# A change to a kernel

A Trainium2 kernel in raw Bass. Each change is traced through the code before it is run; then its result is given, and at the end why.

## The inputs

From the reference program:

~~~python
kernel_name = 'mk_prb_d2_jaxref_r8_11c064'
~~~

The reference program's inputs, by name, type and shape:

~~~text
L0_attn_h: float32 [4, 256, 256]
L0_attn_Wq_c: float32 [256, 64]
L0_attn_Wq_up: float32 [64, 2048]
L0_attn_Wk: float32 [256, 128]
L0_attn_Wv: float32 [256, 128]
L0_attn_W_comp: float32 [4096, 128]
L0_attn_q_norm_w: float32 [128]
L0_attn_k_norm_w: float32 [128]
L0_attn_sink: float32 [16]
L0_attn_Wg: float32 [4, 512, 256]
L0_attn_Wo: float32 [1024, 256]
L0_ffn_sw1: float32 [2, 256, 176]
L0_ffn_sb1: float32 [2, 176]
L0_ffn_sw2: float32 [2, 176, 256]
L0_ffn_sb2: float32 [2, 256]
L0_ffn_rw1: float32 [32, 256, 176]
L0_ffn_rb1: float32 [32, 176]
L0_ffn_rw2: float32 [32, 176, 256]
L0_ffn_rb2: float32 [32, 256]
L0_ffn_router_w: float32 [256, 32]
L0_ffn_router_b: float32 [32]
L1_attn_Wq: float32 [256, 256]
L1_attn_bq: float32 [256]
L1_attn_Wk: float32 [128, 256]
L1_attn_bk: float32 [128]
L1_attn_Wv: float32 [128, 256]
L1_attn_bv: float32 [128]
L1_attn_Wo: float32 [256, 256]
L1_attn_bo: float32 [256]
L1_attn_rand_matrix: float32 [8, 16]
L1_ffn_gate_kernel: float32 [256, 8]
L1_ffn_wi_0: float32 [8, 256, 256]
L1_ffn_wi_1: float32 [8, 256, 256]
L1_ffn_wo: float32 [8, 256, 256]
~~~

## The kernel

This version passes the check below. Parts that the changes do not touch are left out, as marked.

~~~python
from contextlib import ExitStack
import numpy as np
import concourse.bass as bass
from concourse import mybir
F32 = mybir.dt.float32
BF16 = mybir.dt.bfloat16
I32 = mybir.dt.int32
U32 = mybir.dt.uint32
ALU = mybir.AluOpType
ACT = mybir.ActivationFunctionType
AX = mybir.AxisListType.X
P = 128
B, S, HID = 4, 256, 256
# ... lines 14 to 69 left out
def build(nc, a, out):
    ctx = ExitStack()
    sb = lambda name, cols, dt=F32, rows=P: ctx.enter_context(nc.sbuf_tensor(name, [rows, cols], dt))
    sem = lambda name: ctx.enter_context(nc.semaphore(name))
    v3 = lambda ap, n: ap.rearrange("p (a b) -> p a b", a=n)
    with ctx:
# ... lines 76 to 87 left out
        TA = sb("tiles", 3072)
# ... lines 89 to 100 left out
        BEFORE = sb("before", P)
# ... lines 102 to 155 left out
        KRAW, KTMP = TA[:, 0:NT * D], TA[:, NT * D:2 * NT * D]
        o2 = 2 * NT * K0 * E0
        B1 = WC[0:E0 + NSH, o2:o2 + DH]
        KWR = TA[0:NB * B, 2816:2816 + D]
        LOGIT = WC[:, o2 + DH + D:o2 + DH + D + NT * E0]
        CUM = WC[:, o2 + DH + D + NT * E0:o2 + DH + D + 2 * NT * E0]
        CKR = TA[0:NB * B, 2560:2560 + 2 * D]
# ... lines 163 to 262 left out
        YG = [cut1(K0 * HID) for _ in range(TPB)]
        QTB = [cut1(4 * P) for _ in range(2)]
        PTB = [cut1(4 * P) for _ in range(2)]
        AOB = [cut1(4 * P) for _ in range(2)]
# ... lines 267 to 291 left out
        def attention_step(eng, step, g, section, only=None):
# ... lines 293 to 312 left out
        def query_rotate(pool, g, j):
# ... lines 314 to 319 left out
            for half in range(2):
                q3 = v3(QB[j], H)[:, half * HH:(half + 1) * HH, :]
                x1, x2 = q3[:, :, 0:HR], q3[:, :, HR:ROPE]
                room = SW2[:, :] if ahead(g) else TA[:, half * 4 * HH * HR:(half + 1) * 4 * HH * HR]
# ... lines 324 to 493 left out
        def query_squares(dve, st, g, j):
# ... lines 495 to 499 left out
            room = SW1 if ahead(g) else TA
# ... lines 501 to 624 left out
        shA = v3(TA[:, 0:NSH * HF], NSH)
        shB = v3(TA[:, NSH * HF:2 * NSH * HF], NSH)
        wgT = [TA[:, 2 * NSH * HF + i * HID:2 * NSH * HF + (i + 1) * HID] for i in range(2)]
        kraw3 = v3(KRAW, NT)
        with nc.Block() as block:
            @block.sync
            def _(sp):
# ... lines 632 to 690 left out
            @block.gpsimd
            def _(pool):
                st = Steps(pool, pool1)
                nc.gpsimd.memset(ZERO[:, :], 0.0).then_inc(zero_set, 1)
                pool.wait_ge(zero_set, 1)
                nc.gpsimd.memset(MHALF[:, :], -0.5).then_inc(const_set, 1)
                pool.wait_ge(const_set, 1)
                nc.gpsimd.memset(ONESB[:, :], 1.0).then_inc(const_set, 1)
                pool.wait_ge(const_set, 2)
                nc.gpsimd.memset(TA[32:64, NSH * HF:2 * NSH * HF], 1.0).then_inc(const_set, 1)
                pool.wait_ge(const_set, 3)
                nc.gpsimd.memset(QCT[:, NT * P:], 0.0).then_inc(const_set, 1)
                pool.wait_ge(const_set, 4)
                layernorm_pool(pool, 1, range(NT))
                def scatter(t0, t1):
                    for t in range(t0, t1):
                        for k in range(K0):
                            nc.gpsimd.indirect_dma_start(
                                xs0, bass.IndirectOffsetOnAxis(ap=SLOT[:, t * K0 + k:t * K0 + k + 1], axis=0),
                                xn3[:, t, :], None).then_inc(scat0, 16)
                pool.wait_ge(slots_ok, 1)
                pool.wait_ge(zero_done, 16 * (NT0Z // 4))
                scatter(0, NT)
                pool.wait_ge(css, 1)
                nc.gpsimd.tensor_scalar(CM[0:NB * B, 1:2], CM[0:NB * B, 0:1], 1.0 / D, RMS_EPS, ALU.mult, ALU.add).then_inc(kvp, 1)
                pool.wait_ge(kvp, 1)
                nc.gpsimd.tensor_tensor(CM[0:NB * B, 2:3], CM[0:NB * B, 1:2], MHALF[0:NB * B, 0:1], ALU.pow).then_inc(crr, 1)
                pool.wait_ge(kss, 1)
                nc.gpsimd.tensor_scalar(RR[:, 0:NT], SSQ[:, 0:NT], 1.0 / D, RMS_EPS, ALU.mult, ALU.add).then_inc(kvp, 1)
                pool.wait_ge(kvp, 2)
                nc.gpsimd.tensor_tensor(RR[:, NT:2 * NT], RR[:, 0:NT], MHALF[:, 0:NT], ALU.pow).then_inc(krr, 1)
                pool.wait_ge(qc_sb, 2)
                for g in (-1, 0):
                    attention_step(pool, attention_pool, g, (0, 0), only=-1)
            @block.scalar
            def _(act):
                for t in range(NT):
                    act.wait_ge(xt_ps, t + 1)
                    nc.scalar.activation(xnT3[:, :, t * P:(t + 1) * P], v3(ps[t % 2][:, 0:HID], KC), ACT.Copy).then_inc(xt_sb, 1)
                act.wait_ge(b1_ps, 1)
                nc.scalar.activation(B1A[:, :], ps[3][:, 0:E0 + NSH], ACT.Copy).then_inc(b1_sb, 1)
                nc.scalar.activation(B1B[:, :], ps[3][0:DHB, 64:64 + E0 + NSH], ACT.Copy).then_inc(b1_sb, 1)
                act.wait_ge(b1_sb, 2)
                act.wait_ge(const_set, 4)
                def shared_relu(i):
                    hf, s, c = i // 4, i // 2 % 2, i % 2
                    act.wait_ge(sh_ps, i + 1)
                    if hf and not s and not c:
                        act.wait_ge(so_ps, NT // 2)
                    if c == 0:
                        nc.scalar.activation(shA[:, s, :], ps[4 + i % 2][:, :], ACT.Relu,
                                             bias=B1A[:, E0 + s:E0 + s + 1]).then_inc(sh_sb, 1)
                    else:
                        nc.scalar.activation(shB[0:DHB, s, :], ps[4 + i % 2][0:DHB, :], ACT.Relu,
                                             bias=B1B[:, E0 + s:E0 + s + 1]).then_inc(sh_sb, 1)
                for i in range(4):
                    shared_relu(i)
                act.wait_ge(gates_sub, 1)
                nc.scalar.activation(GATE[:, :], GATE[:, :], ACT.Exp).then_inc(gates_exp, 1)
                for i in range(4, 8):
                    shared_relu(i)
                for n in range(2):
                    act.wait_ge(qc_ps, n + 1)
                    nc.scalar.activation(QCT[:, n * 512:(n + 1) * 512], ps[4 + n][0:QC, :], ACT.Copy).then_inc(qc_sb, 1)
                act.wait_ge(v2_ps, 1)
                nc.scalar.activation(V2A[0:WIN, :], ps[3][0:WIN, :], ACT.Copy).then_inc(v2_sb, 1)
                act.wait_ge(slots_ok, 2)
                def take_folded(h):
                    act.wait_ge(wf_ps, h + 1)
                    nc.scalar.activation(wc3[:, h, :], ps[6 + h % 2][:, 0:HID], ACT.Copy).then_inc(wf_sb, 1)
                for h in range(H):
                    act.wait_ge(wt_ps, h + 1)
                    nc.scalar.activation(wgT[h % 2], ps[4 + h % 2][:, 0:HID], ACT.Copy).then_inc(wt_sb, 1)
                    if h >= 1:
                        take_folded(h - 1)
                take_folded(H - 1)
                act.wait_ge(scat0, 16 * NT * K0)
                for g in (-1, 0):
                    attention_step(act, attention_act, g, (0, 0), only=-1)
            @block.vector
            def _(dve):
# ... lines 772 to 843 left out
            @block.tensor
            def _(pe):
# ... lines 846 to 960 left out
        def expert_parts(before, ntile, xs, ys, loads, scattered, n_scattered, stages):
# ... lines 962 to 969 left out
            xt = [TA[:, i * HID:(i + 1) * HID] for i in range(4)]
            xT = [TA[:, (4 + i) * HID:(5 + i) * HID] for i in range(2)]
            hs = [TA[:, (6 + i) * HID:(7 + i) * HID] for i in range(2)]
            hT = [TA[:, (8 + i) * HID:(9 + i) * HID] for i in range(2)]
            yt = [TA[:, (10 + i) * HID:(11 + i) * HID] for i in range(2)]
# ... lines 975 to 1012 left out
                    if on(0):
                        if not early(g, 4):
                            await_tiles(sp, xT_ps, g - 3)
                        sp.dma_start(xt[q], xs[bass.ds(g * P, P), :]).then_inc(ld[q], 16)
                run(sp, step)
            def tensor(pe):
                for s, n in loads:
                    pe.wait_ge(s, n)
                def step(g, q, rounds, on, expert):
                    if on(0):
                        await_dma(pe, ld, q, rounds(4, 0) * 16 + 16)
                        for k in range(KC):
                            ins = nc.tensor.transpose(ps[q % 2][:, k * P:(k + 1) * P], xt[q][:, k * P:(k + 1) * P], IDN[:, :])
                        ins.then_inc(xT_ps, 1)
                    if on(1):
                        await_tiles(pe, xT_sb, g)
                        stages["up"](expert(1), ps[2 + (q + 1) % 2], xT[(q + 1) % 2]).then_inc(h_ps, 1)
                    if on(2):
                        await_tiles(pe, h_sb, g - 1)
                        stages["turn"](ps[4 + q % 2], hs[q % 2]).then_inc(hT_ps, 1)
                    if on(3):
                        await_tiles(pe, hT_sb, g - 2)
                        if not early(g, 5):
                            await_tiles(pe, y_sb, g - 4)
                        stages["down"](expert(3), ps[6 + (q + 1) % 2], hT[(q + 1) % 2]).then_inc(y_ps, 1)
                run(pe, step, mybir.EngineType.PE, (1, 3))
            def scalar(act, ahead_of=None):
                def step(g, q, rounds, on, expert):
                    if on(0):
                        await_tiles(act, xT_ps, g + 1)
                        if not early(g, 2):
                            await_tiles(act, h_ps, g - 1)
                        nc.scalar.activation(xT[q % 2], ps[q % 2][:, 0:HID], ACT.Copy).then_inc(xT_sb, 1)
                    if stages["act_mid"] and on(1):
                        await_tiles(act, h_ps, g)
                        if not early(g, 3):
                            await_tiles(act, hT_ps, g - 2)
                        stages["act_mid"](ps[2 + (q + 1) % 2], hs[(q + 1) % 2]).then_inc(mid, 1)
                    if on(2):
                        await_tiles(act, hT_ps, g - 1)
                        if not early(g, 4):
                            await_tiles(act, y_ps, g - 3)
                        stages["act_turn"](expert(2), ps[4 + q % 2], hT[q % 2], hT_sb)
                    if on(3):
                        if not stages["dve_mid"]:
                            await_tiles(act, y_ps, g - 2)
                            if not early(g, 5):
                                await_dma(act, stq, (q + 1) % 2, rounds(2, 3) * 16)
                            nc.scalar.activation(yt[(q + 1) % 2], ps[6 + (q + 1) % 2][:, 0:HID], ACT.Copy).then_inc(y_sb, 1)
                        await_tiles(act, y_sb, g - 2)
                        act.dma_start(ys[bass.ds((g - 3) * P, P), :], yt[(q + 1) % 2]).then_inc(stq[(q + 1) % 2], 16)
                run(act, step, mybir.EngineType.Activation, (2,) if stages["bias"] else (), ahead_of)
            def vector(dve, ahead_of=None):
                def step(g, q, rounds, on, expert):
                    if on(1):
                        await_tiles(dve, h_ps, g)
                        if not early(g, 3):
                            await_tiles(dve, hT_ps, g - 2)
                        stages["dve_mid"](ps[2 + (q + 1) % 2], hs[(q + 1) % 2]).then_inc(h_sb, 1)
                    if on(3):
                        await_tiles(dve, y_ps, g - 2)
                        if not early(g, 5):
                            await_dma(dve, stq, (q + 1) % 2, rounds(2, 3) * 16)
                        nc.vector.tensor_copy(yt[(q + 1) % 2], ps[6 + (q + 1) % 2][:, 0:HID]).then_inc(y_sb, 1)
                run(dve, step, ahead_of=ahead_of)
            return sync, tensor, scalar, vector
        def up0(e, bank, xt):
            w = rw3[:, bass.ds(e, 1), :]
            for k in range(KC):
                ins = nc.tensor.matmul(bank[:, 0:DH], xt[:, k * P:(k + 1) * P], w[:, 0, k * DH:(k + 1) * DH],
                                       start=(k == 0), stop=(k == KC - 1))
            return ins
        def turn0(bank, h):
            nc.tensor.transpose(bank[:, 0:P], h[:, 0:P], IDN[:, :])
            return nc.tensor.transpose(bank[0:DHB, P:2 * P], h[:, P:DH], IDN[:, :])
        def act_turn0(e, bank, hT, done):
            nc.scalar.activation(hT[:, 0:P], bank[:, 0:P], ACT.Relu, bias=B1A[:, bass.ds(e, 1)])
            nc.scalar.activation(hT[0:DHB, P:2 * P], bank[0:DHB, P:2 * P], ACT.Relu, bias=B1B[:, bass.ds(e, 1)]).then_inc(done, 1)
        def down0(e, bank, hT):
            w = rw3[:, bass.ds(e, 1), :]
# ... lines 1093 to 1104 stand in the diff
        with nc.Block() as block:
            @block.sync
            def _(sp):
# ... lines 1108 to 1113 stand in the diff
            def _(pe):
# ... lines 1115 to 1120 stand in the diff
                for g in (0, 1):
                    query_squares(dve, dve_steps(dve, 0), g, g)
                def norms(g):
                    if g in (NT0 - 2, NT0 - 1):
                        query_norm(dve, (NT0 - 2, NT0 - 1).index(g), (NT0 - 2, NT0 - 1).index(g))
                parts0[3](dve, norms)
        def turn_tokens(pe, t):
            pe.wait_ge(xn_ok, NT + t + 1)
            wait(pe, x1t_sb, t - 1)
            for k in range(KC):
                ins = nc.tensor.transpose(ps[t % 2][:, k * P:(k + 1) * P], xn3[:, t, k * P:(k + 1) * P], IDN[:, :])
            ins.then_inc(x1t_ps, 1)
        def logits(pe, t):
            pe.wait_ge(x1t_sb, t + 1)
            for k in range(KC):
                ins = nc.tensor.matmul(ps[2][:, t * E1:(t + 1) * E1], xnT3[:, k, t * P:(t + 1) * P],
                                       RTW[:, k * E1:(k + 1) * E1], start=(k == 0), stop=(k == KC - 1))
            return ins
        def take_tokens(act, t):
            act.wait_ge(x1t_ps, t + 1)
            nc.scalar.activation(xnT3[:, :, t * P:(t + 1) * P], v3(ps[t % 2][:, 0:HID], KC), ACT.Copy).then_inc(x1t_sb, 1)
        with nc.Block() as block:
            @block.sync
            def _(sp):
                for e in range(E1):
                    w = rw13[:, e, :]
                    for k in range(KC):
                        for m, n in enumerate(("L1_ffn_wi_0", "L1_ffn_wi_1")):
                            sp.dma_start(w[:, (2 * k + m) * MI:(2 * k + m + 1) * MI], a[n][e, k * P:(k + 1) * P, :]).then_inc(ld_e1, 16)
                        sp.dma_start(w[:, 2 * KC * MI + k * HID:2 * KC * MI + (k + 1) * HID],
                                     a["L1_ffn_wo"][e, k * P:(k + 1) * P, :]).then_inc(ld_e1, 16)
                for i, (n, r) in enumerate((("Wq", 0), ("Wq", P), ("Wk", 0), ("Wv", 0), ("Wo", 0), ("Wo", P))):
                    sp.dma_start(WR1[:, i * HID:(i + 1) * HID], a["L1_attn_" + n][r:r + P, :]).then_inc(ld_w1, 16)
                for i in range(NT1Z // 4):
                    sp.dma_start(xs1[i * 4 * P:(i + 1) * 4 * P, :].rearrange("(c p) d -> p c d", p=P),
                                  bc(ZERO[:, :].unsqueeze(1), [P, 4, HID])).then_inc(zero1, 16)
                sp.dma_start(v3(RTW[:, 0:KC * E1], KC), a["L1_ffn_gate_kernel"].rearrange("(k p) e -> p k e", p=P)).then_inc(ld_s1, 16)
                for n, lo, w in (("bq", 0, HID), ("bk", HID, P), ("bv", HID + P, P)):
                    sp.dma_start(BQKV[:, lo:lo + w], a["L1_attn_" + n].partition_broadcast(P)).then_inc(ld_s1, 16)
                sp.dma_start(BO, a["L1_attn_bo"].partition_broadcast(P)).then_inc(ld_s1, 16)
                sp.wait_ge(rb_zero, 1)
                for h in range(HKV):
                    sp.dma_start(RBT[h * R1:(h + 1) * R1, h * D1:(h + 1) * D1], a["L1_attn_rand_matrix"]).then_inc(ld_r1, 16)
                sp.wait_ge(zero1, 16 * (NT1Z // 4))
            @block.gpsimd
            def _(pool):
                nc.gpsimd.memset(RBT, 0.0).then_inc(rb_zero, 1)
                for r in range(2):
                    pool.wait_ge(tile_sems[1][r], in_ring(NT0, 2, r))
                run_attention(pool, attention_pool)
                layernorm_pool(pool, 2, MOST)
            @block.tensor
            def _(pe):
                run_attention(pe, attention_pe)
                pe.wait_ge(ld_s1, 16 * 5)
                for t in MOST:
                    turn_tokens(pe, t)
                    if t:
                        logits(pe, t - 1)
                logits(pe, MOST[-1])
            @block.scalar
            def _(act):
                nc.scalar.activation(SINK[:, 3 * H:], SINK[:, 2 * H:3 * H], ACT.Exp).then_inc(es_ok, 1)
                run_attention(act, attention_act)
                for t in MOST:
                    take_tokens(act, t)
            @block.vector
            def _(dve):
                dve.wait_ge(es_ok, 1)
                for r in range(2):
                    dve.wait_ge(tile_sems[1][r], in_ring(NT0, 2, r))
                def norm_most():
                    dve.wait_ge(q_ev, (NT + 1) * NG)
                    dve.wait_ge(comb, NT - 1)
                    layernorm_dve(dve, dve_steps(dve, 2), 2, MOST)
                run_attention(dve, attention_dve, norm_most)
        o1 = base
        NHK = H1 + HKV
        HF1 = NHK * D1
        QKV = cut1(NT * 2 * HID)
# ... lines 1201 to 1249 left out
        with nc.Block() as block:
            @block.sync
            def _(sp):
                parts1[0](sp)
                for b in range(B):
                    for j in range(TPB):
                        t = b * TPB + j
                        sp.wait_ge(o_ok, t + 1)
                        sp.dma_start(heads1[t * P:(t + 1) * P, :], VOUT[:, t * HID:(t + 1) * HID]).then_inc(hst, 16)
                    sp.wait_ge(hst, 16 * TPB * (b + 1))
                    for j in range(TPB):
                        t = b * TPB + j
                        hh = H1 // TPB
                        src = heads1[b * S:(b + 1) * S, j * hh * D1:(j + 1) * hh * D1].rearrange("(g l) (h d) -> h g l d", l=H1, d=D1)
                        sp.dma_start(VIN[:, t * HID:(t + 1) * HID].rearrange("p (l d) -> p l d", l=H1), src).then_inc(hld[b], 16)
                rows = out.rearrange("b (j p) d -> (b j) p d", p=P)
                for t in range(NT):
                    sp.wait_ge(f_ok, t + 1)
                    sp.dma_start(rows[t], x3[:, t, :]).then_inc(f_st, 16)
                sp.wait_ge(f_st, 16 * NT)
            @block.gpsimd
            def _(pool):
                layernorm_pool(pool, 3, LAST)
                pool.wait_ge(slots_ok, 3)
                for t in range(NT):
                    for k in range(K1):
                        nc.gpsimd.indirect_dma_start(
                            xs1, bass.IndirectOffsetOnAxis(ap=SLOT[:, t * K1 + k:t * K1 + k + 1], axis=0),
                            xn3[:, t, :], None).then_inc(scat1, 16)
                ft = FEAT.rearrange("p (t n f) -> p t n f", t=NT, n=NHK)
                for t in range(NT):
                    pool.wait_ge(sin_ok, 1 if t == 0 else NT // 2)
                    wait(pool, prf_rd, t - 1)
                    nc.gpsimd.tensor_tensor(PRF[t % 2].rearrange("p (h k f) -> p h k f", h=H1, k=HKV),
                                            bc(ft[:, t, 0:H1].unsqueeze(2), [P, H1, HKV, D1]),
                                            bc(ft[:, t, H1:].unsqueeze(1), [P, H1, HKV, D1]), ALU.mult).then_inc(prf_ok, 1)
                pool.wait_ge(ld_s1, 16 * 5)
                for t in range(NT):
                    nc.gpsimd.tensor_tensor(x3[:, t, :], x3[:, t, :], BO, ALU.add).then_inc(bo_ok, 1)
                for r in range(2):
                    pool.wait_ge(tile_sems[1][r], in_ring(NT0, 2, r) + in_ring(NT1, 2, r))
                pool.wait_ge(prf_rd, NT)
                for t in range(NT):
                    for k in range(K1):
                        i = t * K1 + k
                        nc.gpsimd.indirect_dma_start(XN[:, i * HID:(i + 1) * HID], None, ys1,
                                                     bass.IndirectOffsetOnAxis(ap=SLOT[:, i:i + 1], axis=0)).then_inc(fgat[t // TPB], 16)
            @block.scalar
            def _(act):
                for t in LAST:
                    take_tokens(act, t)
                act.wait_ge(wt1_ps, 1)
                for k in range(KC):
                    nc.scalar.activation(WT1[:, k * 2 * HID:(k + 1) * 2 * HID], ps[6 + k][:, :], ACT.Copy).then_inc(wt1_sb, 1)
                nc.scalar.activation(WOT, ps[4][:, :], ACT.Copy).then_inc(wt1_sb, 1)
                nc.scalar.activation(RBD, ps[5][:, 0:HKV * R1], ACT.Copy).then_inc(wt1_sb, 1)
                act.wait_ge(gates_sub, 2)
                nc.scalar.activation(GATE[:, 0:NT * K1], GATE[:, 0:NT * K1], ACT.Exp).then_inc(gates_exp, 1)
                def angles_out(i):
                    act.wait_ge(u_ps, 2 * i + 2)
                    n = 2 * NHK * R1
                    nc.scalar.activation(ANG[:, i * n:(i + 1) * n], ps[2 + i][:, 0:n], ACT.Copy).then_inc(u_sb, 1)
                for t in range(NT):
                    act.wait_ge(d_ok, t + 1)
                    nc.scalar.activation(TURN[:, t * HF1:(t + 1) * HF1], qkv3[:, t, 0:HF1], ACT.Square).then_inc(sq_ok, 1)
                    act.wait_ge(dT_ps, t + 1)
                    wait(act, u_ps, t - 1)
                    nc.scalar.activation(DT[t % 2], ps[t % 2][:, 0:3 * P], ACT.Copy).then_inc(dT_sb, 1)
                    if t >= 2 and t % 2 == 0:
                        angles_out(t // 2 - 1)
                angles_out(NT // 2 - 1)
                act.wait_ge(ssum, 1)
                nc.scalar.activation(RNORM, SSN, ACT.Sqrt).then_inc(root, 1)
                def features(g):
                    if g in (2, 4):
                        for i in range(g - 2, g):
                            act.wait_ge(u_ok, i + 1)
                            f = FEAT[:, i * 2 * HF1:(i + 1) * 2 * HF1]
                            nc.scalar.activation(f, f, ACT.Sin, scale=2 * 3.1415925).then_inc(sin_ok, 1)
                parts1[2](act, features)
                for t in range(NT):
                    act.wait_ge(oT_ps, t + 1)
                    wait(act, ao_ps, t - 1)
                    nc.scalar.activation(OT[t % 2], ps[4 + t % 2][:, 0:HID], ACT.Copy).then_inc(oT_sb, 1)
            @block.vector
            def _(dve):
# ... lines 1336 to 1385 left out
                _, _, _, h_sb1, hT_ps1, _, _, _, silu1 = tile_sems[2]
                hs = [TA[:, (6 + i) * HID:(7 + i) * HID] for i in range(2)]
# ... lines 1388 to 1442 left out
            @block.tensor
            def _(pe):
# ... lines 1445 to 1522 left out
~~~

## The check

Each version is built for the chip and then run in the instruction-level simulator with its race detector on. The run must end, and the outputs must be finite and agree with the reference within bounds. A version can fail by a data race, a semaphore race, a deadlock, NaN or inf, wrong values, a read of memory that it has not written, or a refusal by the build. The simulator fills memory that was never written with NaN and refuses most reads of bytes that still belong to an earlier tile.

## Change 1, to the kernel above

~~~diff
--- before.py
+++ after.py
@@ -1093,12 +1093,6 @@
             nc.tensor.matmul(bank[:, 0:HID], hT[:, 0:P], w[:, 0, W2A:W2B], start=True, stop=False)
             return nc.tensor.matmul(bank[:, 0:HID], hT[0:DHB + 1, P:2 * P], w[0:DHB + 1, 0, W2B:EW0], start=False, stop=True)
         ones_set = sem("ones_set")
-        with nc.Block() as block:
-            @block.gpsimd
-            def _(pool):
-                for i in range(2):
-                    nc.gpsimd.memset(TA[32:64, (8 + i) * HID + P:(9 + i) * HID], 1.0).then_inc(ones_set, 1)
-                    pool.wait_ge(ones_set, i + 1)
         parts0 = expert_parts(0, NT0, xs0, ys0, [(ld_ex, 16 * 5), (ld_ex2, 16 * 20)], scat0, 16 * NT * K0,
                      dict(E=E0, up=up0, turn=turn0, down=down0, act_mid=None, bias=True, body=12, act_turn=act_turn0,
                           dve_mid=lambda bank, h: nc.vector.tensor_copy(h[:, 0:DH], bank[:, 0:DH])))
@@ -1108,6 +1102,8 @@
                 parts0[0](sp)
             @block.gpsimd
             def _(pool):
+                for i in range(2):
+                    nc.gpsimd.memset(TA[32:64, (8 + i) * HID + P:(9 + i) * HID], 1.0).then_inc(ones_set, 1)
                 for g in (0, 1):
                     query_rotate(pool, g, g)
             @block.tensor
@@ -1115,6 +1111,7 @@
                 parts0[1](pe)
             @block.scalar
             def _(act):
+                act.wait_ge(ones_set, 2)
                 parts0[2](act)
             @block.vector
             def _(dve):
~~~

### Trace

1. The hunks.
- Hunk 1 removes a standalone `nc.Block()` holding two Pool memsets of `TA[32:64, (8+i)*HID+P:(9+i)*HID]` to 1.0. Each had `then_inc(ones_set, 1)` and `pool.wait_ge(ones_set, i + 1)`. The block's end boundary goes with it.
- Hunk 2 places the same memsets at the head of the Pool stream of the expert block, without the Pool waits, ahead of `query_rotate(pool, g, g)`.
- Hunk 3 adds `act.wait_ge(ones_set, 2)` before `parts0[2](act)`.

2. Bytes written, with HID=256 and P=128.
- i=0 writes columns 2176:2304 and i=1 writes columns 2432:2560, partitions 32 to 63.
- `hT[0]` is TA 2048:2304 and `hT[1]` is TA 2304:2560, so each memset fills `hT[i][32:64, P:2P]`.
- Operands, engine and shapes are unchanged: SBUF fp32 on GpSimd, start partition 32.

3. Do the memsets conflict with each other once the Pool waits are gone? The Trainium skill, GPSIMD Engine Reference, warns that consecutive Pool instructions are no barrier between Q7 cores, which matters when one touches what the other wrote. Columns 2176:2304 and 2432:2560 are disjoint and a memset reads nothing, so no order is needed.

4. Semaphore `ones_set`. It gets two increments of 1 in total, both printed. The only wait is `act.wait_ge(ones_set, 2)`. The value 2 is reachable only when both memsets have completed, in whichever order. Pool waits for nothing before them, so this wait cannot close a cycle.

5. ACT writes into hT. `act_turn0` writes `hT[:, 0:P]` (2048:2176 or 2304:2432), outside the memset columns. It also writes `hT[0:DHB, P:2*P]`, in the same columns. DHB is defined in omitted lines. `down0` reads row DHB as the ones row, which lies in 32:64. If DHB=32 the writes are disjoint, and if DHB is larger they overlap on rows 32 to DHB-1. In both cases every ACT instruction of this block stands behind `act.wait_ge(ones_set, 2)`, so the relu values land after the ones.

6. The reader of the ones is `nc.tensor.matmul(..., hT[0:DHB + 1, P:2 * P], ...)` in `down0` on PE. PE has no wait on `ones_set`. Is it ordered all the same?
- Stage 3 begins with `await_tiles(pe, hT_sb, g - 2)`.
- `hT_sb` is incremented by the second activation of `act_turn0` through `then_inc(done, 1)`.
- Step g=2: ACT turns tile 0 into `hT[0]` and hT_sb reaches 1. Step g=3: PE waits for 1 and reads `hT[(3+1)%2] = hT[0]`.
- Step g=3: ACT writes `hT[1]`. Step g=4: PE waits for 2 and reads `hT[1]`. Middle and last steps wait for higher counts.
- Each increment comes from an instruction issued after ACT saw `ones_set` at 2. The chain is memset completion, ACT wait, activation completion, PE wait, matmul. The read follows the write.
- The body of `await_tiles` is left out.

7. Pool neighbours. The removed waits held Pool until the memsets completed. Now `query_rotate` follows directly. Its scratch is `SW2[:, :] if ahead(g) else TA[:, half*4*HH*HR:(half+1)*4*HH*HR]`. The definitions of `ahead`, HH and HR are left out. The calls with g=0,1 run beside the expert loop, whose `xt` slots occupy TA 0:1024 and `xT` 1024:1536. A TA room starting at column 0 would already collide with the live `xt` loads. Since that loop holds TA, these calls have to be the `ahead` ones using SW2. A TA room would also need to exceed 2176 columns to reach the memsets. No printed line puts a Pool access on those bytes.

8. Other engines in the block, none of which wait on `ones_set`.
- SP loads `xt[q]` into 0:1024.
- DVE writes `hs` into 1536:2048 and `yt` into 2560:3072. `yt[0]` starts at 2560, exactly where the second memset ends.
- `query_squares` uses `SW1 if ahead(g) else TA`, with the same g=0,1 as in step 7.
- PE reads xt, xT and hs before stage 3.
All of these miss 2176:2304 and 2432:2560.

9. Earlier users of those bytes belong to the preceding block: `wgT` within TA. The memsets were the first Pool work of the block following it. They are still the first Pool work of the block following it, so one boundary still separates them. What disappears is the boundary after the memsets, and steps 5, 6 and 8 cover each access it protected. DMAs left in flight by the first block faced two boundaries and now face one. Consumers here wait on `loads`, `ld` and the scatter count by semaphore, and that block's ACT stream already has `act.wait_ge(scat0, 16 * NT * K0)`.

10. Weighing. No fault is certain or shown possible by the printed lines. The riskiest new access is PE's read of the ones row in `down0`, closed by `act.wait_ge(ones_set, 2)` together with `await_tiles(pe, hT_sb, g - 2)`. The residual risk is the unseen `ahead(g)` choice of scratch, which would surface as a data race. The version is expected to pass.

Verdict before the run: it passes the check (chance of passing: 85 in 100).

### Result

The version failed with a data race.

~~~text
RaceCondition: Serialization hazard (Pool instruction with Q7 core 0 writing SBUF partitions 32-47 then Pool instruction with Q7 core 2 writing SBUF partitions 32-47): the earlier instruction is Pool instruction #68 and engine Pool is only synchronized with Pool instructions through #66 when the current instruction issues; two Q7 cores both reading, or both writing, the same 16 SBUF partitions at the same time can corrupt data and hang the Pool engine (seen on trn2 hardware). Make the Pool engine wait for the earlier instruction's completion before it issues the current one.
Earlier instruction:
I-1195 :  PL Memset out=[dt.float32@tiles_set+100736:[[3072, 32], [1, 128]]] mode=Const constant=1065353216  update:S[ones_set]++1
Current instruction:
I-1197 :  PL TensorTensor wait:S[a_q_squares]>=1 out=[dt.float32@rms_set:[[32, 128], [1, 16]]] in=[dt.float32@rms_set:[[32, 128], [1, 16]], dt.float32@minus_half_set:[[192, 128], [1, 16]]] op=AluOpType.pow  update:S[a_q_mean]++1
~~~

## Trying a fix

In the message, the earlier instruction, #68, is the second memset: `tiles_set+100736` is 32 * 3072 + 2432, so i = 1. Its operand starts at partition 32, so Q7 core 0 writes partitions 32-47. The current instruction is a `pow` on `rms_set` over 128 partitions, likely from `query_rotate`, and there core 2 has 32-47. Its wait for `a_q_squares` does not cover the memset: Pool is synchronized only through #66. Disjoint columns do not help, because the hazard is two cores on the same partitions. The change dropped `pool.wait_ge(ones_set, i + 1)`, and `act.wait_ge(ones_set, 2)` holds only ACT. Pool needs its own wait for both memsets. One wait after the loop covers every later Pool instruction; the memsets share a start partition and need none between them. The printed `TA[32:64, ...]` memset in the first block already has its wait.

~~~diff
--- before.py
+++ after.py
@@ -1105,4 +1105,5 @@
                 for i in range(2):
                     nc.gpsimd.memset(TA[32:64, (8 + i) * HID + P:(9 + i) * HID], 1.0).then_inc(ones_set, 1)
+                pool.wait_ge(ones_set, 2)
                 for g in (0, 1):
                     query_rotate(pool, g, g)
~~~

The two memsets give `ones_set` exactly 2, so the wait passes only after both have completed, and every Pool instruction of `query_rotate` issues behind it. The memsets wait for nothing in this block, so no cycle can form, and no count changes. The remaining risk is a fault that the first one hid, such as an access that relied on the removed block boundary. The printed lines show none, so a pass is likely. Chance of passing: 93 in 100.

The patched version passed the check.

The run confirms that one `pool.wait_ge(ones_set, 2)` after the loop closes the reported fault, with no wait between the two memsets; the patched version was not run on a chip. The patch cures the fault: Pool itself now waits for both completions. It gives up only the overlap of the memsets with Pool's later instructions. The removed block and ACT's wait stay as changed. That `query_rotate` issues the `pow` was a guess at left-out lines, marked likely.

## Why change 1 failed

The rule comes from the message: two Q7 cores must not both read, or both write, the same 16 SBUF partitions at once, whatever the bytes. Before the change, `pool.wait_ge(ones_set, i + 1)` and a block end protected these lines.

On trn2 such an overlap has been seen to corrupt data and hang the engine, as the message says; whether the cores meet depends on timing, and this version was not run on a chip.

The trace in hindsight. Step 7 went wrong. It saw that "`query_rotate` follows directly", compared only the columns of the scratch room, and closed with "No printed line puts a Pool access on those bytes." It assumed that Pool neighbours conflict only on shared bytes.

Step 2 recorded "start partition 32" and no step compared it with the partitions of the Pool instructions that follow. The printed first block offered the sign: every Pool memset there, its own `TA[32:64, ...]` memset included, is followed by a Pool wait. The change dropped the like wait after its own two memsets.

Step 9's claim that steps 5, 6 and 8 cover each access the boundary protected is false, since Pool's own later instructions were protected too. Step 10 called PE's read of the ones row the riskiest new access and placed the residual risk in `ahead(g)`, but the fault is between two Pool instructions on different tensors.

Step 3's "no order is needed" is borne out: the patched version passed with no wait between the two memsets. Its reason, disjoint columns, is not enough under the message's rule; both memsets also start at partition 32.

To carry over. When a change removes a Pool self-wait after a Pool instruction, compare that instruction's start partition and partition range (here those of `TA[32:64, ...]`), not only its bytes, with the following Pool instructions. If one of them covers some of the same partitions from a different start partition, and both read or both write there, check that Pool itself waits for the completion, or that an explicit drain or a block end stands between them.
